# A change to a kernel

A Trainium2 kernel in Tile for eight cores. Each change is traced through the code before it is run; then its result is given, and at the end why.

## The inputs

From the reference program:

~~~python
kernel_name = 'mk_xattn_ffn_d1_seqx_r2_d8ec2c'
~~~

The reference program's inputs, by name, type and shape, before any split over the cores:

~~~text
x: bfloat16 [8, 100, 512]
ctx_1024: bfloat16 [8, 722, 512]
L0_xattn_in_proj_w: bfloat16 [1536, 512]
L0_xattn_in_proj_b: bfloat16 [1536]
L0_xattn_out_proj_w: bfloat16 [512, 512]
L0_xattn_out_proj_b: bfloat16 [512]
L0_xattn_wq: bfloat16 [512, 512]
L0_xattn_bq: bfloat16 [512]
L0_xattn_wk: bfloat16 [512, 512]
L0_xattn_bk: bfloat16 [512]
L0_xattn_wv: bfloat16 [512, 512]
L0_xattn_bv: bfloat16 [512]
L0_xattn_w1: bfloat16 [2048, 512]
L0_xattn_b1: bfloat16 [2048]
L0_xattn_w2: bfloat16 [512, 2048]
L0_xattn_b2: bfloat16 [512]
L0_xattn_g1: bfloat16 [512]
L0_xattn_be1: bfloat16 [512]
L0_xattn_g2: bfloat16 [512]
L0_xattn_be2: bfloat16 [512]
L0_xattn_g3: bfloat16 [512]
L0_xattn_be3: bfloat16 [512]
L0_ffn_Wg: bfloat16 [512, 8]
L0_ffn_w1: bfloat16 [512, 2048]
L0_ffn_w2: bfloat16 [2048, 512]
~~~

## The kernel

This version passes the check below.

~~~python
from concourse import mybir
import concourse.bass as bass
BF = mybir.dt.bfloat16
F32 = mybir.dt.float32
ACT = mybir.ActivationFunctionType
ALU = mybir.AluOpType
AX = mybir.AxisListType
T = 100
M = 722
D = 512
KD = 4
EPS = 1e-05
SCALE = 1.0 / (512.0 ** 0.5)
ALL = ("core_a", "core_b", "hbm")
GROUPS = [list(range(8))]
MB = [(b * 128, 128 if b < 5 else 82) for b in range(6)]
ROWS = [
    ("a", "in_proj_b", 12),
    ("a", "out_proj_b", 4),
    ("b", "bv", 4),
    ("b", "g1", 4),
    ("b", "be1", 4),
    ("b", "g2", 4),
    ("b", "be2", 4),
    ("c", "b2", 4),
    ("c", "g3", 4),
    ("c", "be3", 4),
]
def input_shard_spec():
    return {
        "x": (ALL, None, None),
        "ctx_1024": (ALL, None, None),
        "L0_xattn_out_proj_w": (ALL, None),
        "L0_xattn_wq": (None, ("core_a", "core_b")),
        "L0_xattn_wk": (None, "hbm"),
        "L0_xattn_wv": (ALL, None),
        "L0_xattn_w1": (ALL, None),
        "L0_xattn_b1": (ALL,),
        "L0_xattn_w2": (None, ALL),
    }
def kernel(tc, ins, outs):
    E = mybir.EngineType
    with (
        tc.sbuf_pool(name="sb", bufs=1) as sb,
        tc.psum_pool(name="ps", bufs=1) as ps,
        tc.manual_schedule(engines={E.PE, E.Pool, E.DVE, E.Activation, E.SP}),
    ):
        body(tc, ins, outs[0], sb, ps)
def body(tc, ins, out, sb, ps):
    nc = tc.nc
    V, S, G, PE, SP = nc.vector, nc.scalar, nc.gpsimd, nc.tensor, nc.sync
    def tile(shape, dt, name):
        return sb.tile(shape, dt, name=name)
    def acc(name):
        return (
            ps.tile([128, 512], F32, name=name + "A", tag="accA", bufs=1)[:, 0:256],
            ps.tile([128, 512], F32, name=name + "B", tag="accB", bufs=1)[:, 0:256],
        )
    def mm(name, dt=F32):
        return ps.tile([128, 512 if dt == F32 else 1024], dt, name=name, tag="mm", bufs=3)
    def pre(name, dt=F32):
        return ps.tile([128, 512 if dt == F32 else 1024], dt, name=name, tag="pre", bufs=2)
    def pair(p):
        return p[:, 0 : 2 * T].rearrange("p (a b) -> p a b", a=2)
    def W(nm):
        return ins["L0_xattn_" + nm]
    def after(dma, ins_):
        tc.add_manual_dep(dma.ins, ins_.ins.name, mybir.DependencyInfo(mybir.DependencyClass.Sync, mybir.DependencyReason.DATA), reason="dma order")
    ident = tile([128, 128], BF, "ident")
    G.memset(ident[:], 0.0)
    G.affine_select(out=ident[:], in_=ident[:], compare_op=ALU.not_equal, fill=1.0, base=0,
                    pattern=[[-1, 128]], channel_multiplier=1)
    warm = tile([128, 512], BF, "warm")
    V.memset(warm[:], 0.0)
    mhalf = tile([128, 1], F32, "mhalf")
    V.memset(mhalf[:], -0.5)
    ones1 = tile([1, T], BF, "ones1")
    V.memset(ones1[:], 1.0)
    x_sb = tile([T, D], BF, "x_sb")
    SP.dma_start(out=x_sb[:], in_=ins["x"].rearrange("b t d -> (b t) d"))
    inw = W("in_proj_w").rearrange("(m k p) d -> m p k d", m=3, p=128)
    wq_s = tile([128, KD, D], BF, "wq_s")
    for h in range(2):
        SP.dma_start(out=wq_s[:, 2 * h : 2 * h + 2, :], in_=inw[0][:, 2 * h : 2 * h + 2, :])
    vecs, row, nrow = {}, {}, {}
    bq_x = tile([128, KD], BF, "bq_x")
    b1_sh = tile([128, 2], BF, "b1_sh")
    def load_vecs(grp, names, eng):
        if grp not in vecs:
            n = sum(c for g, _, c in ROWS if g == grp)
            vecs[grp], nrow[grp] = tile([128, 128], BF, "vecs" + grp), n
            G.memset(vecs[grp][:], 0.0)
            r = 0
            for g, nm, c in ROWS:
                if g == grp:
                    row[nm] = (grp, r, c)
                    r += c
        for nm in names:
            _, r, c = row[nm]
            eng.dma_start(out=vecs[grp][r : r + c, :], in_=W(nm).rearrange("(r c) -> r c", c=128))
    load_vecs("a", ["in_proj_b", "out_proj_b"], SP)
    wo_sh = tile([64, D], BF, "wo_sh")
    SP.dma_start(out=wo_sh[:], in_=W("out_proj_w")[:, :])
    wv_s = tile([128, KD, D], BF, "wv_s")
    SP.dma_start(out=wv_s[:], in_=inw[2])
    wk_s = tile([128, KD, D], BF, "wk_s")
    for h in range(2):
        SP.dma_start(out=wk_s[:, :, h * 256 : (h + 1) * 256], in_=inw[1][:, :, h * 256 : (h + 1) * 256])
    wk_sh = tile([128, KD, 256], BF, "wk_sh")
    SP.dma_start(out=wk_sh[:], in_=W("wk").rearrange("(p k) d -> p k d", p=128))
    wq_c = tile([128, KD, 128], BF, "wq_c")
    SP.dma_start(out=wq_c[:], in_=W("wq").rearrange("(p k) d -> p k d", p=128))
    wv_sh = tile([64, D], BF, "wv_sh")
    SP.dma_start(out=wv_sh[:], in_=W("wv")[:, :])
    wg = tile([128, KD, 8], BF, "wg")
    dum = ps.tile([128, 512], F32, name="dum", tag="dum", bufs=1)
    def keep(n, w=512):
        for _ in range(n):
            PE.matmul(dum[:, 0:w], warm[:, 0:128], warm[:, 0:w], start=True, stop=True)
    keep(6)
    mc = tile([1, 64], BF, "mc")
    ec = tile([1, 8, 64], BF, "ec")
    m1 = [tile([128, 128], BF, "m1%d" % h) for h in range(2)]
    e1 = [tile([128, 8, 128], BF, "e1%d" % h) for h in range(2)]
    m2a = tile([128, 258], BF, "m2a")
    e2a = tile([128, 8, 258], BF, "e2a")
    m2b = tile([128, 256], BF, "m2b")
    e2b = tile([128, 8, 256], BF, "e2b")
    m3 = tile([128, KD * 256], BF, "m3")
    e3 = tile([128, 8, KD * 256], BF, "e3")
    m5 = tile([128, 2], BF, "m5")
    e5 = tile([128, 8, 2], BF, "e5")
    m4 = [tile([128, D], BF, "m4%d" % h) for h in range(2)]
    e4 = [tile([128, 8, D], BF, "e4%d" % h) for h in range(2)]
    OUT = [(0, 256), (256, 256)]
    fin = [tile([T, w], BF, "fin%d" % i) for i, (_, w) in enumerate(OUT)]
    eo = [tile([T, 8, w], BF, "eo%d" % i) for i, (_, w) in enumerate(OUT)]
    pairs = {"c": (ec, mc), "1a": (e1[0], m1[0]), "1b": (e1[1], m1[1]), "2a": (e2a, m2a), "2b": (e2b, m2b), "3": (e3, m3),
             "5": (e5, m5), "4a": (e4[0], m4[0]), "4b": (e4[1], m4[1]), "o0": (eo[0], fin[0]), "o1": (eo[1], fin[1])}
    order = list(pairs)
    with tc.collective(replica_groups=GROUPS, shared_outs=[e[:] for e, _ in pairs.values()], sems=len(pairs)) as cc:
        def bcast(nm):
            dst, src = pairs[nm]
            i = order.index(nm)
            inc = cc.remote_dma_broadcast_einops(dst[:], src[:], remote_sem=cc.sems[i], repeat="R p f -> S p R f")
            cc.wait_inc(cc.sems[i], inc, acquire=[dst[:]])
        vT_f, vT_b = {}, {}
        def load_cols(grp, f32=True):
            n = nrow[grp]
            p = mm("vps" + grp, BF)
            PE.transpose(p[:, 0:n], vecs[grp][0:n, :], ident[0:n, 0:n])
            if f32:
                vT_f[grp] = tile([128, n], F32, "vTf" + grp)
                V.tensor_copy(vT_f[grp][:], p[:, 0:n])
            vT_b[grp] = tile([128, n], BF, "vTb" + grp)
            V.tensor_copy(vT_b[grp][:], p[:, 0:n])
        def vT(nm, k):
            g, r, _ = row[nm]
            return vT_f[g][:, r + k : r + k + 1]
        def vB(nm, k):
            g, r, _ = row[nm]
            return vT_b[g][:, r + k : r + k + 1]
        def rows(p, nm, start, stop=False):
            g, r, _ = row[nm]
            for k in range(KD):
                PE.matmul(p(k), ident[:, r + k : r + k + 1].to_broadcast([128, T]), vecs[g][:, :],
                          start=start(k), stop=stop and k == KD - 1)
        def stats(srcs, nm, eps=EPS, between=None):
            st = tile([T, len(srcs), 6], F32, "st" + nm)
            mv = tile([T, 2], F32, "mv" + nm)
            rs = tile([T, 1], F32, "rs" + nm)
            for i, s in enumerate(srcs):
                V.bn_stats(st[:, i, :], s)
                if i == 0 and between:
                    between()
            V.bn_aggr(mv[:], st[:].rearrange("p a b -> p (a b)"))
            V.tensor_scalar(out=mv[:, 1:2], in0=mv[:, 1:2], scalar1=eps, scalar2=None, op0=ALU.add)
            G.tensor_tensor(out=rs[:], in0=mv[:, 1:2], in1=mhalf[0:T, :], op=ALU.pow)
            return mv, rs
        def center(srcs, mv, gain, nm):
            n = tile([T, D], BF, "n" + nm)
            for h in range(2):
                c = slice(h * 256, (h + 1) * 256)
                V.scalar_tensor_tensor(out=n[:, c], in0=srcs[h], scalar=mv[:, 0:1], in1=gain[:, c], op0=ALU.subtract, op1=ALU.mult)
            return n
        def scale_T(n, rs, nm):
            dr = tile([T, T], BF, "dr" + nm)
            V.tensor_scalar(out=dr[:], in0=ident[0:T, 0:T], scalar1=rs[:], scalar2=None, op0=ALU.mult)
            dst = tile([128, KD, T], BF, "T" + nm)
            pT = [mm("pT%s%d" % (nm, h)) for h in range(2)]
            for k in range(KD):
                PE.matmul(pT[k // 2][:, (k % 2) * T : (k % 2 + 1) * T], n[:, k * 128 : (k + 1) * 128], dr[:], start=True, stop=True)
            copy2(dst, pT[0], pT[1])
            return dst
        def gain_rows(nm, dt=BF):
            p = pre("p" + nm)
            rows(lambda k: p[0:T, k * 128 : (k + 1) * 128], nm, lambda k: k == 0, True)
            t = tile([T, D], dt, "rows_" + nm)
            S.copy(t[:], p[0:T, :])
            return t
        def copy2(dst, p0, p1):
            V.tensor_copy(dst[:, 0:2, :], pair(p0))
            S.copy(dst[:, 2:4, :], pair(p1))
        def proj_T(lhs, rhs, nm, scale, bias=None):
            dst = tile([128, KD, T], BF, nm)
            for h in range(2):
                p = mm("p%s%d" % (nm, h))
                for j in range(2):
                    o = 2 * h + j
                    for k in range(KD):
                        PE.matmul(p[:, j * T : (j + 1) * T], lhs(k, o), rhs[:, k, :], start=(k == 0), stop=(k == KD - 1))
                if bias is not None:
                    V.scalar_tensor_tensor(out=dst[:, 2 * h : 2 * h + 2, :], in0=pair(p), scalar=scale,
                                           in1=bias[:, 2 * h : 2 * h + 2].unsqueeze(2).to_broadcast([128, 2, T]),
                                           op0=ALU.mult, op1=ALU.add)
                elif h == 0:
                    V.tensor_scalar(out=dst[:, 0:2, :], in0=pair(p), scalar1=scale, scalar2=None, op0=ALU.mult)
                else:
                    S.mul(dst[:, 2:4, :], pair(p), scale)
            return dst
        mv0, rs0 = stats([x_sb[:]], "0")
        G.dma_start(out=bq_x[:], in_=W("bq").rearrange("(p k) -> p k", k=KD))
        load_vecs("b", ["bv", "g1", "be1", "g2", "be2"], G)
        wqT = tile([128, KD, D], BF, "wqT")
        def wq_T(h):
            ps_ = [mm("pwq%d%d" % (h, i), BF) for i in range(2)]
            for b in range(KD):
                for kk in range(2):
                    PE.transpose(ps_[b // 2][:, (b % 2) * 256 + kk * 128 : (b % 2) * 256 + kk * 128 + 128],
                                 wq_s[:, 2 * h + kk, b * 128 : (b + 1) * 128], ident[:])
            for i in range(2):
                dst = wqT[:, 2 * i : 2 * i + 2, h * 256 : (h + 1) * 256]
                src = ps_[i][:, 0:512].rearrange("p (a b) -> p a b", a=2)
                if i == 0:
                    V.tensor_copy(dst, src)
                else:
                    S.copy(dst, src)
        t_n = tile([T, D], BF, "t_n")
        V.tensor_scalar(out=t_n[:], in0=x_sb[:], scalar1=mv0[:, 0:1], scalar2=rs0[:], op0=ALU.subtract, op1=ALU.mult)
        wq_T(0)
        load_cols("a")
        pwo = pre("pwo", BF)
        for k in range(KD):
            PE.transpose(pwo[:, k * 64 : (k + 1) * 64], wo_sh[:, k * 128 : (k + 1) * 128], ident[0:64, 0:64])
        tT = tile([128, KD, T], BF, "tT")
        pt = [ps.tile([128, 1024], BF, name="ptT%d" % h, tag="acc" + "AB"[h], bufs=1) for h in range(2)]
        for k in range(KD):
            PE.transpose(pt[k // 2][:, (k % 2) * T : (k % 2 + 1) * T], t_n[:, k * 128 : (k + 1) * 128], ident[0:T, 0:T])
        copy2(tT, pt[0], pt[1])
        wq_T(1)
        woT = tile([128, KD, 64], BF, "woT")
        V.tensor_copy(woT[:], pwo[:, 0:256].rearrange("p (k f) -> p k f", k=KD))
        qT = proj_T(lambda k, o: wqT[:, k, o * 128 : (o + 1) * 128], tT, "qT", 1.0, vT_f["a"][:, 0:KD])
        pcr = pre("pcr")
        for k in range(KD):
            PE.matmul(pcr[0:1, 0:64], vB("in_proj_b", 8 + k), woT[:, k, :], start=(k == 0), stop=(k == KD - 1))
        V.tensor_copy(mc[:], pcr[0:1, 0:64])
        bcast("c")
        pb = pre("pb")
        for b in range(KD):
            for k in range(KD):
                PE.matmul(pb[:, b * 64 : (b + 1) * 64], wv_s[:, k, b * 128 : (b + 1) * 128], woT[:, k, :],
                          start=(k == 0), stop=(k == KD - 1))
        V.tensor_copy(m1[0][:], pb[:, 0:128])
        bcast("1a")
        m1_done = S.copy(m1[1][:], pb[:, 128:256])
        bcast("1b")
        mem = tile([128, 6, D], BF, "mem")
        ctx = ins["ctx_1024"].rearrange("b m d -> (b m) d")
        w1_sh = tile([128, 2, D], BF, "w1_sh")
        d = SP.dma_start(out=w1_sh[:], in_=W("w1").rearrange("(k p) d -> p k d", p=128))
        after(d, m1_done)
        SP.dma_start(out=mem[:, 0:3, :], in_=ctx[0:384, :].rearrange("(k p) d -> p k d", p=128))
        gT = proj_T(lambda k, o: wk_s[:, k, o * 128 : (o + 1) * 128], qT, "gT", SCALE)
        psc = mm("psc")
        for k in range(KD):
            PE.matmul(psc[0:T, 0:T], gT[:, k, :], tT[:, k, :], start=(k == 0), stop=(k == KD - 1))
        pa = pre("pa")
        for k in range(KD):
            PE.matmul(pa[:, 0:256], wq_c[:, k, :], wk_sh[:, k, :], start=(k == 0), stop=(k == KD - 1))
        for j in range(2):
            for k in range(KD):
                PE.matmul(pa[:, 256 + j : 257 + j], wk_sh[:, k, j * 128 : (j + 1) * 128], bq_x[:, k : k + 1],
                          start=(k == 0), stop=(k == KD - 1))
        ptn = pre("ptn")
        PE.matmul(ptn[0:T, :], ident[0:T, 0:T], t_n[:], start=True, stop=False)
        rows(lambda k: ptn[0:T, k * 128 : (k + 1) * 128], "out_proj_b", lambda k: False)
        nmx = tile([T, 1], F32, "nmx")
        V.tensor_reduce(out=nmx[:], in_=psc[0:T, 0:T], axis=AX.X, op=ALU.max, negate=True)
        p_sb = tile([T, T], BF, "p_sb")
        rsum = tile([T, 1], F32, "rsum")
        S.activation(out=p_sb[:], in_=psc[0:T, 0:T], func=ACT.Exp, bias=nmx[:], accum_out=rsum[:])
        m2_done = S.copy(m2a[:], pa[:, 0:258])
        bcast("2a")
        d = SP.dma_start(out=mem[:, 3:5, :], in_=ctx[384:640, :].rearrange("(k p) d -> p k d", p=128))
        after(d, m2_done)
        SP.dma_start(out=mem[0:82, 5, :], in_=ctx[640:722, :])
        w2_sh = tile([128, KD, 256], BF, "w2_sh")
        SP.dma_start(out=w2_sh[:], in_=W("w2").rearrange("(k p) d -> p k d", p=128))
        SP.dma_start(out=wg[:], in_=ins["L0_ffn_Wg"].rearrange("(k p) d -> p k d", p=128))
        SP.dma_start(out=b1_sh[:], in_=W("b1").rearrange("(j p) -> p j", p=128))
        load_vecs("c", ["b2", "g3", "be3"], SP)
        ppt = mm("ppt", BF)
        PE.transpose(ppt[0:T, 0:T], p_sb[:], ident[0:T, 0:T])
        g1r = gain_rows("g1")
        pT = tile([T, T], BF, "pT")
        V.tensor_copy(pT[:], ppt[0:T, 0:T])
        dl = tile([T, T], BF, "dl")
        V.tensor_scalar(out=dl[:], in0=ident[0:T, 0:T], scalar1=rsum[:], scalar2=None, op0=ALU.mult)
        sT = tile([128, KD, T], BF, "sT")
        pst = [mm("psT%d" % h) for h in range(2)]
        for k in range(KD):
            PE.matmul(pst[k // 2][:, (k % 2) * T : (k % 2 + 1) * T], t_n[:, k * 128 : (k + 1) * 128], pT[:], start=True, stop=True)
        PE.matmul(ptn[0:T, :], ones1[:], ec[:, :, :], start=False, stop=True)
        copy2(sT, pst[0], pst[1])
        tnb = tile([T, D], BF, "tnb")
        S.copy(tnb[:], ptn[0:T, :])
        pwv = mm("pwv", BF)
        for k in range(KD):
            PE.transpose(pwv[:, k * 64 : (k + 1) * 64], wv_sh[:, k * 128 : (k + 1) * 128], ident[0:64, 0:64])
        S.copy(m2b[:], pwv[:, 0:256])
        bcast("2b")
        el = tile([T, 1], F32, "el")
        V.tensor_scalar(out=el[:], in0=rsum[:], scalar1=EPS, scalar2=rsum[:], op0=ALU.mult, op1=ALU.mult)
        a_sa = acc("a_sa")
        def sa_part(h, ks):
            for k in ks:
                PE.matmul(a_sa[h][0:T, :], sT[:, k, :], e1[k // 2][:, 4 * h : 4 * h + 4, (k % 2) * 64 : (k % 2 + 1) * 64],
                          start=(k == 0), stop=False)
        for h in range(2):
            sa_part(h, (0, 1))
        for h in range(2):
            sa_part(h, (2, 3))
            PE.matmul(a_sa[h][0:T, :], dl[:], tnb[:, h * 256 : (h + 1) * 256], start=False, stop=True)
        memT = tile([128, KD, M], BF, "memT")
        def mem_T(part, h):
            p = pre("pmT%d%d" % (part, h), BF)
            o0 = 384 * part
            w = (384, 338)[part]
            for j in range(2):
                for b in range(3):
                    o, n = MB[3 * part + b]
                    c = j * w + b * 128
                    PE.transpose(p[:, c : c + n], mem[0:n, 3 * part + b, (2 * h + j) * 128 : (2 * h + j + 1) * 128], ident[0:n, 0:n])
            return memT[:, 2 * h : 2 * h + 2, o0 : o0 + w], p[:, 0 : 2 * w].rearrange("p (a b) -> p a b", a=2)
        pw1 = mm("pw1", BF)
        for k in range(KD):
            for j in range(2):
                PE.transpose(pw1[:, k * 256 + j * 128 : k * 256 + j * 128 + 128], w1_sh[:, j, k * 128 : (k + 1) * 128], ident[:])
        load_cols("b", False)
        sa = [a_sa[h][0:T, :] for h in range(2)]
        mv1, rs1 = stats(sa, "1", el[:])
        n1 = center(sa, mv1, g1r, "1")
        S.copy(m3[:], pw1[:])
        bcast("3")
        S.copy(*mem_T(0, 0))
        mT01 = mem_T(0, 1)
        pr = pre("pr")
        rows(lambda k: pr[0:T, k * 128 : (k + 1) * 128], "bv", lambda k: k == 0)
        rows(lambda k: pr[0:T, k * 128 : (k + 1) * 128], "be1", lambda k: False)
        x1T = scale_T(n1, rs1, "1")
        S.copy(*mT01)
        prc = mm("prc")
        for o in range(KD):
            for k in range(KD):
                PE.matmul(prc[:, o : o + 1], e2a[:, 2 * k + o // 2, (o % 2) * 128 : (o % 2) * 128 + 128], vB("be1", k),
                          start=(k == 0), stop=(k == KD - 1))
        rcs = tile([128, KD], F32, "rcs")
        V.tensor_tensor(out=rcs[:], in0=prc[:, 0:KD], in1=e2a[:, 0:2, 256:258], op=ALU.add)
        V.tensor_scalar(out=rcs[:], in0=rcs[:], scalar1=SCALE, scalar2=None, op0=ALU.mult)
        cT = proj_T(lambda k, o: e2a[:, 2 * k + o // 2, (o % 2) * 128 : (o % 2) * 128 + 128], x1T, "cT", SCALE, rcs)
        mT10, mT11 = mem_T(1, 0), mem_T(1, 1)
        for k in range(KD):
            PE.matmul(pr[0:T, k * 128 : (k + 1) * 128], x1T[:, k, :], ident[:, :], start=False, stop=(k == KD - 1))
        V.tensor_copy(*mT10)
        S.copy(*mT11)
        rb = tile([T, D], BF, "rb")
        S.copy(rb[:], pr[0:T, :])
        CH = [(0, 384), (384, 338)]
        mx = tile([T, 2], F32, "mx")
        nmx = tile([T, 2], F32, "nmx_c")
        pe = tile([T, M], BF, "pe")
        sm = tile([T, 2], F32, "sm")
        pcs = [mm("pcs%d" % c) for c in range(2)]
        def scores(c):
            o, n = CH[c]
            for k in range(KD):
                PE.matmul(pcs[c][0:T, 0:n], cT[:, k, :], memT[:, k, o : o + n], start=(k == 0), stop=(k == KD - 1))
        scores(0)
        scores(1)
        pw2 = [ps.tile([128, 1024], BF, name="pw2%d" % h, tag="acc" + "AB"[h], bufs=1) for h in range(2)]
        for hh in range(2):
            for j in range(2):
                for kk in range(2):
                    k = 2 * hh + kk
                    c = j * 256 + kk * 128
                    PE.transpose(pw2[hh][:, c : c + 128], w2_sh[:, k, j * 128 : (j + 1) * 128], ident[:])
        pb1 = pre("pb1")
        for j in range(2):
            for k in range(KD):
                PE.matmul(pb1[:, j : j + 1], m3[:, k * 256 + j * 128 : k * 256 + j * 128 + 128], vB("be2", k),
                          start=(k == 0), stop=(k == KD - 1))
        g2r = tile([T, D], BF, "rows_g2")
        pg2 = pre("pg2")
        rows(lambda k: pg2[0:T, k * 128 : (k + 1) * 128], "g2", lambda k: k == 0, True)
        V.tensor_reduce(out=nmx[:, 0:1], in_=pcs[0][0:T, 0:384], axis=AX.X, op=ALU.max, negate=True)
        S.activation(out=pe[:, 0:384], in_=pcs[0][0:T, 0:384], func=ACT.Exp, bias=nmx[:, 0:1], accum_out=sm[:, 0:1])
        S.copy(m4[0][:], pw2[0][:, 0:512])
        bcast("4a")
        V.tensor_reduce(out=mx[:, 0:1], in_=pcs[1][0:T, 0:338], axis=AX.X, op=ALU.max, negate=True)
        V.tensor_tensor(out=nmx[:, 1:2], in0=nmx[:, 0:1], in1=mx[:, 0:1], op=ALU.min)
        dm_ = tile([T, 1], F32, "dm_")
        V.tensor_tensor(out=dm_[:], in0=nmx[:, 1:2], in1=nmx[:, 0:1], op=ALU.subtract)
        a0 = tile([T, 1], F32, "a0")
        S.activation(out=pe[:, 384:722], in_=pcs[1][0:T, 0:338], func=ACT.Exp, bias=nmx[:, 1:2], accum_out=sm[:, 1:2])
        S.activation(out=a0[:], in_=dm_[:], func=ACT.Exp)
        V.tensor_tensor(out=m5[:], in0=pb1[:, 0:2], in1=b1_sh[:], op=ALU.add)
        bcast("5")
        da = tile([T, T], BF, "da")
        V.tensor_scalar(out=da[:], in0=ident[0:T, 0:T], scalar1=a0[:], scalar2=None, op0=ALU.mult)
        peT = tile([128, 6, T], BF, "peT")
        ppe = [mm("ppe%d" % c) for c in range(2)]
        for c in (1, 0):
            for j in range(3):
                o, n = MB[3 * c + j]
                PE.matmul(ppe[c][0:n, j * T : (j + 1) * T], pe[:, o : o + n], da[:] if c == 0 else ident[0:T, 0:T],
                          start=True, stop=True)
            if c == 0:
                V.tensor_copy(peT[:, 0:3, :], ppe[0][:, 0 : 3 * T].rearrange("p (a b) -> p a b", a=3))
            else:
                S.copy(peT[:, 3:5, :], ppe[1][:, 0 : 2 * T].rearrange("p (a b) -> p a b", a=2))
                S.copy(peT[0:82, 5, :], ppe[1][0:82, 2 * T : 3 * T])
        S.copy(g2r[:], pg2[0:T, :])
        m4_done = S.copy(m4[1][:], pw2[1][:, 0:512])
        bcast("4b")
        l2 = tile([T, 1], F32, "l2")
        V.scalar_tensor_tensor(out=l2[:], in0=sm[:, 0:1], scalar=a0[:], in1=sm[:, 1:2], op0=ALU.mult, op1=ALU.add)
        dl2 = tile([T, T], BF, "dl2")
        V.tensor_scalar(out=dl2[:], in0=ident[0:T, 0:T], scalar1=l2[:], scalar2=None, op0=ALU.mult)
        el2 = tile([T, 1], F32, "el2")
        f1 = tile([128, KD, 2048], BF, "f1")
        f1_src = ins["L0_ffn_w1"].rearrange("(k p) f -> p k f", p=128)
        f2 = tile([128, 16, D], BF, "f2")
        f2_src = ins["L0_ffn_w2"].rearrange("(k p) f -> p k f", p=128)
        for h in range(2):
            d = SP.dma_start(out=f1[:, :, h * 1024 : (h + 1) * 1024], in_=f1_src[:, :, h * 1024 : (h + 1) * 1024])
            after(d, m4_done)
        for h in range(2):
            for q in range(2):
                SP.dma_start(out=f2[:, q * 8 : (q + 1) * 8, h * 256 : (h + 1) * 256], in_=f2_src[:, q * 8 : (q + 1) * 8, h * 256 : (h + 1) * 256])
        a_ca = acc("a_ca")
        uT = tile([128, KD, T], BF, "uT")
        for h in range(2):
            p = mm("puT%d" % h)
            for j in range(2):
                d = 2 * h + j
                for i, b in enumerate((3, 4, 5, 0, 1, 2)):
                    o, n = MB[b]
                    PE.matmul(p[:, j * T : (j + 1) * T], mem[0:n, b, d * 128 : (d + 1) * 128], peT[0:n, b, :],
                              start=(i == 0), stop=(i == 5))
            if h == 0:
                V.tensor_copy(uT[:, 0:2, :], pair(p))
            else:
                S.copy(uT[:, 2:4, :], pair(p))
        V.tensor_scalar(out=el2[:], in0=l2[:], scalar1=EPS, scalar2=l2[:], op0=ALU.mult, op1=ALU.mult)
        for h in range(2):
            PE.matmul(a_ca[h][0:T, :], dl2[:], rb[:, h * 256 : (h + 1) * 256], start=True, stop=False)
        for h in range(2):
            for k in range(KD):
                PE.matmul(a_ca[h][0:T, :], uT[:, k, :], e2b[:, 4 * h : 4 * h + 4, k * 64 : (k + 1) * 64], start=False,
                          stop=(k == KD - 1))
        ca = [a_ca[h][0:T, :] for h in range(2)]
        mv2, rs2 = stats(ca, "2", el2[:])
        n2 = center(ca, mv2, g2r, "2")
        b1c = tile([128, 16], F32, "b1c")
        V.tensor_copy(b1c[:].rearrange("p (a b) -> p a b", a=8), e5[:, :, :])
        gb3 = gain_rows("g3", F32)
        xb = tile([T, D], F32, "xb")
        xb16 = tile([T, D], BF, "xb16")
        px = pre("pxb")
        rows(lambda k: px[0:T, k * 128 : (k + 1) * 128], "be3", lambda k: k == 0)
        PE.matmul(px[0:T, :], ident[0:T, 0:T], x_sb[:], start=False, stop=True)
        a_ff = acc("a_ff")
        keep(5)
        x2T = scale_T(n2, rs2, "2")
        sxb = tile([T, 1], F32, "sxb")
        S.activation(out=xb[:], in_=px[0:T, :], func=ACT.Identity, accum_out=sxb[:])
        nxm = tile([T, 1], F32, "nxm")
        G.tensor_scalar(out=nxm[:], in0=sxb[:], scalar1=-1.0 / D, scalar2=0.0, op0=ALU.mult, op1=ALU.add)
        G.tensor_scalar(out=xb16[:], in0=xb[:], scalar1=nxm[:], scalar2=1.0, op0=ALU.add, op1=ALU.mult)
        onesT = tile([T, 128], BF, "onesT")
        G.memset(onesT[:], 1.0)
        identn = tile([T, T], BF, "identn")
        G.tensor_scalar(out=identn[:], in0=ident[0:T, 0:T], scalar1=-1.0 / D, scalar2=0.0, op0=ALU.mult, op1=ALU.add)
        rows(lambda k: a_ff[k // 2][0:T, (k % 2) * 128 : (k % 2) * 128 + 128], "b2", lambda k: k % 2 == 0)
        rows(lambda k: a_ff[k // 2][0:T, (k % 2) * 128 : (k % 2) * 128 + 128], "be2", lambda k: False)
        def ffn_up(lhs, rhs, nm, bias, hooks={}):
            h = tile([128, 16, T], BF, "h" + nm)
            for q in range(8):
                p = mm("ph%s%d" % (nm, q))
                for j in range(2):
                    f = 2 * q + j
                    for k in range(KD):
                        PE.matmul(p[:, j * T : (j + 1) * T], lhs(k, f), rhs[:, k, :], start=(k == 0), stop=(k == KD - 1))
                if bias is None:
                    if q % 2 == 0:
                        V.tensor_scalar(out=h[:, 2 * q : 2 * q + 2, :], in0=pair(p), scalar1=0.0, scalar2=None, op0=ALU.max)
                    else:
                        S.activation(out=h[:, 2 * q : 2 * q + 2, :], in_=pair(p), func=ACT.Relu)
                else:
                    for j in range(2):
                        f = 2 * q + j
                        src = p[:, j * T : (j + 1) * T]
                        if q % 2 == 0:
                            V.tensor_scalar(out=h[:, f, :], in0=src, scalar1=bias[:, f : f + 1], scalar2=0.0, op0=ALU.add, op1=ALU.max)
                        else:
                            S.activation(out=h[:, f, :], in_=src, func=ACT.Relu, bias=bias[:, f : f + 1])
                if q in hooks:
                    hooks[q]()
            return h
        def ffn_down(dst, h, rhs, start):
            for hh in range(2):
                for f in range(16):
                    PE.matmul(dst[hh][0:T, :], h[:, f, :], rhs(f, hh), start=start and f == 0, stop=(f == 15))
        def add_x2():
            for k in range(KD):
                PE.matmul(a_ff[k // 2][0:T, (k % 2) * 128 : (k % 2) * 128 + 128], x2T[:, k, :], ident[:, :], start=False, stop=False)
        h1 = ffn_up(lambda k, f: e3[:, f // 2, k * 256 + (f % 2) * 128 : k * 256 + (f % 2) * 128 + 128], x2T, "1", b1c, {7: add_x2})
        ffn_down(a_ff, h1, lambda f, hh: e4[hh][:, f // 2, (f % 2) * 256 : (f % 2) * 256 + 256], False)
        pn = [mm("pn%d" % h) for h in range(2)]
        for k in range(KD):
            PE.matmul(pn[k // 2][:, (k % 2) * T : (k % 2 + 1) * T], xb16[:, k * 128 : (k + 1) * 128], ident[0:T, 0:T],
                      start=(k % 2 == 0), stop=False)
        keep(6)
        ff = [a_ff[h][0:T, :] for h in range(2)]
        mv3, rs3 = stats(ff, "3")
        z16 = tile([T, D], BF, "z16")
        sz = tile([T, 2], F32, "sz")
        for h in range(2):
            c = slice(h * 256, (h + 1) * 256)
            V.scalar_tensor_tensor(out=z16[:, c], in0=ff[h], scalar=mv3[:, 0:1], in1=gb3[:, c], op0=ALU.subtract, op1=ALU.mult,
                                   accum_out=sz[:, h : h + 1])
        V.tensor_tensor(out=sz[:, 0:1], in0=sz[:, 0:1], in1=sz[:, 1:2], op=ALU.add)
        dr3 = tile([T, T], BF, "dr3")
        V.tensor_scalar(out=dr3[:], in0=ident[0:T, 0:T], scalar1=rs3[:], scalar2=None, op0=ALU.mult)
        drn = tile([T, T], BF, "drn")
        S.activation(out=drn[:], in_=identn[:], func=ACT.Copy, scale=rs3[:])
        zs = tile([T, 128], BF, "zs")
        V.tensor_scalar(out=zs[:], in0=onesT[:], scalar1=sz[:, 0:1], scalar2=None, op0=ALU.mult)
        n4T = tile([128, KD, T], BF, "n4T")
        for k in range(KD):
            PE.matmul(pn[k // 2][:, (k % 2) * T : (k % 2 + 1) * T], z16[:, k * 128 : (k + 1) * 128], dr3[:], start=False, stop=False)
        for k in range(KD):
            PE.matmul(pn[k // 2][:, (k % 2) * T : (k % 2 + 1) * T], zs[:], drn[:], start=False, stop=(k % 2 == 1))
        copy2(n4T, pn[0], pn[1])
        keep(1)
        xn = tile([T, D], F32, "xn")
        plg = pre("plg")
        top = tile([T, 8], F32, "top")
        nm0 = tile([T, 1], F32, "nm0")
        ex = tile([T, 8], F32, "ex")
        es = tile([T, 1], F32, "es")
        g12 = tile([T, 2], F32, "g12")
        den = tile([T, 1], F32, "den")
        cw = tile([T, 1], F32, "cw")
        ln4 = {}
        def hook0():
            for k in range(KD):
                PE.matmul(plg[0:T, 0:8], n4T[:, k, :], wg[:, k, :], start=(k == 0), stop=(k == KD - 1))
            V.scalar_tensor_tensor(out=xn[:], in0=z16[:], scalar=rs3[:], in1=xb[:], op0=ALU.mult, op1=ALU.add)
        def hook2():
            V.max(top[:], plg[0:T, 0:8])
            ln4["mv"], ln4["rs"] = stats([xn[:]], "4")
        def hook6():
            V.tensor_scalar(out=nm0[:], in0=top[:, 0:1], scalar1=ln4["rs"][:], scalar2=-1.0, op0=ALU.mult, op1=ALU.mult)
            S.activation(out=ex[:], in_=top[:], func=ACT.Exp, bias=nm0[:], scale=ln4["rs"][:], accum_out=es[:])
        h2 = ffn_up(lambda k, f: f1[:, k, f * 128 : (f + 1) * 128], n4T, "2", None, {0: hook0, 2: hook2, 6: hook6})
        V.reciprocal(es[:], es[:])
        V.tensor_scalar(out=g12[:], in0=ex[:, 0:2], scalar1=es[:], scalar2=None, op0=ALU.mult)
        V.tensor_tensor(out=den[:], in0=g12[:, 0:1], in1=g12[:, 1:2], op=ALU.add)
        V.tensor_scalar(out=den[:], in0=den[:], scalar1=1.1920929e-07, scalar2=None, op0=ALU.max)
        V.reciprocal(den[:], den[:])
        V.tensor_scalar(out=g12[:], in0=g12[:], scalar1=den[:], scalar2=ln4["rs"][:], op0=ALU.mult, op1=ALU.mult)
        V.tensor_tensor(out=cw[:], in0=g12[:, 0:1], in1=g12[:, 1:2], op=ALU.add)
        for i, (o, w) in enumerate(OUT):
            p = mm("py%d" % i)
            for f in range(16):
                PE.matmul(p[0:T, 0:w], h2[:, f, :], f2[:, f, o : o + w], start=(f == 0), stop=(f == 15))
            V.scalar_tensor_tensor(out=fin[i][:], in0=p[0:T, 0:w], scalar=cw[:], in1=xn[:, o : o + w], op0=ALU.mult, op1=ALU.add)
            bcast("o%d" % i)
            SP.dma_start(out=out.rearrange("b t d -> t b d")[:, :, o : o + w], in_=eo[i][:])
~~~

## The check

Each version is built for the chip and then run in the instruction-level simulator with its race detector on. The run must end, and the outputs must be finite and agree with the reference within bounds. A version can fail by a data race, a semaphore race, a deadlock, NaN or inf, wrong values, a read of memory that it has not written, or a refusal by the build. The simulator fills memory that was never written with NaN and refuses most reads of bytes that still belong to an earlier tile. Tile gives a tile its slot at its first write; tiles of one tag take their slots in the order in which the code first writes them, while other ready work may be reordered; a deadlock over slots is found when the kernel is built. The race detector takes semaphore waits and drains, with what follows from them, as order. Queue order serves between TensorE's matmuls and transposes, except in the row-tile case below; on another engine it does not order a compute instruction's write after an earlier compute instruction's read, whatever the distance. It also counts as data races, when nothing orders them, two engines on one PSUM bank and 32-partition quadrant, reads included; two matmuls from different row tiles of one tiling mode into one bank and quadrant; and two Pool instructions in which different Q7 cores both read or both write the same 16 partitions, the cores being counted from each operand's start partition. A wait on an engine's compute instruction covers its earlier compute instructions. Most reads of SBUF or PSUM bytes last written under another tensor's name are refused, padding included.

## Change 1, to the kernel above

~~~diff
--- before.py
+++ after.py
@@ -113,10 +113,12 @@
     wv_sh = tile([64, D], BF, "wv_sh")
     SP.dma_start(out=wv_sh[:], in_=W("wv")[:, :])
     wg = tile([128, KD, 8], BF, "wg")
-    dum = ps.tile([128, 512], F32, name="dum", tag="dum", bufs=1)
+    def spare(nm):
+        return ps.tile([128, 512], F32, name=nm, tag="dum", bufs=1)
+    dum = {"t": spare("dum0")}
     def keep(n, w=512):
         for _ in range(n):
-            PE.matmul(dum[:, 0:w], warm[:, 0:128], warm[:, 0:w], start=True, stop=True)
+            PE.matmul(dum["t"][:, 0:w], warm[:, 0:128], warm[:, 0:w], start=True, stop=True)
     keep(6)
     mc = tile([1, 64], BF, "mc")
     ec = tile([1, 8, 64], BF, "ec")
@@ -174,8 +176,7 @@
                 if i == 0 and between:
                     between()
             V.bn_aggr(mv[:], st[:].rearrange("p a b -> p (a b)"))
-            V.tensor_scalar(out=mv[:, 1:2], in0=mv[:, 1:2], scalar1=eps, scalar2=None, op0=ALU.add)
-            G.tensor_tensor(out=rs[:], in0=mv[:, 1:2], in1=mhalf[0:T, :], op=ALU.pow)
+            G.tensor_scalar(out=rs[:], in0=mv[:, 1:2], scalar1=eps, scalar2=-0.5, op0=ALU.add, op1=ALU.pow)
             return mv, rs
         def center(srcs, mv, gain, nm):
             n = tile([T, D], BF, "n" + nm)
@@ -284,7 +285,6 @@
                           start=(k == 0), stop=(k == KD - 1))
         ptn = pre("ptn")
         PE.matmul(ptn[0:T, :], ident[0:T, 0:T], t_n[:], start=True, stop=False)
-        rows(lambda k: ptn[0:T, k * 128 : (k + 1) * 128], "out_proj_b", lambda k: False)
         nmx = tile([T, 1], F32, "nmx")
         V.tensor_reduce(out=nmx[:], in_=psc[0:T, 0:T], axis=AX.X, op=ALU.max, negate=True)
         p_sb = tile([T, T], BF, "p_sb")
@@ -302,7 +302,7 @@
         load_vecs("c", ["b2", "g3", "be3"], SP)
         ppt = mm("ppt", BF)
         PE.transpose(ppt[0:T, 0:T], p_sb[:], ident[0:T, 0:T])
-        g1r = gain_rows("g1")
+        rows(lambda k: ptn[0:T, k * 128 : (k + 1) * 128], "out_proj_b", lambda k: False)
         pT = tile([T, T], BF, "pT")
         V.tensor_copy(pT[:], ppt[0:T, 0:T])
         dl = tile([T, T], BF, "dl")
@@ -320,6 +320,7 @@
             PE.transpose(pwv[:, k * 64 : (k + 1) * 64], wv_sh[:, k * 128 : (k + 1) * 128], ident[0:64, 0:64])
         S.copy(m2b[:], pwv[:, 0:256])
         bcast("2b")
+        load_cols("b", False)
         el = tile([T, 1], F32, "el")
         V.tensor_scalar(out=el[:], in0=rsum[:], scalar1=EPS, scalar2=rsum[:], op0=ALU.mult, op1=ALU.mult)
         a_sa = acc("a_sa")
@@ -347,7 +348,7 @@
         for k in range(KD):
             for j in range(2):
                 PE.transpose(pw1[:, k * 256 + j * 128 : k * 256 + j * 128 + 128], w1_sh[:, j, k * 128 : (k + 1) * 128], ident[:])
-        load_cols("b", False)
+        g1r = gain_rows("g1")
         sa = [a_sa[h][0:T, :] for h in range(2)]
         mv1, rs1 = stats(sa, "1", el[:])
         n1 = center(sa, mv1, g1r, "1")
@@ -355,7 +356,7 @@
         bcast("3")
         S.copy(*mem_T(0, 0))
         mT01 = mem_T(0, 1)
-        pr = pre("pr")
+        pr = spare("pr")
         rows(lambda k: pr[0:T, k * 128 : (k + 1) * 128], "bv", lambda k: k == 0)
         rows(lambda k: pr[0:T, k * 128 : (k + 1) * 128], "be1", lambda k: False)
         x1T = scale_T(n1, rs1, "1")
@@ -376,6 +377,7 @@
         S.copy(*mT11)
         rb = tile([T, D], BF, "rb")
         S.copy(rb[:], pr[0:T, :])
+        dum["t"] = spare("dum1")
         CH = [(0, 384), (384, 338)]
         mx = tile([T, 2], F32, "mx")
         nmx = tile([T, 2], F32, "nmx_c")
@@ -450,30 +452,33 @@
                 SP.dma_start(out=f2[:, q * 8 : (q + 1) * 8, h * 256 : (h + 1) * 256], in_=f2_src[:, q * 8 : (q + 1) * 8, h * 256 : (h + 1) * 256])
         a_ca = acc("a_ca")
         uT = tile([128, KD, T], BF, "uT")
-        for h in range(2):
-            p = mm("puT%d" % h)
+        put = [mm("puT%d" % h) for h in range(2)]
+        def u_part(h, bs):
             for j in range(2):
                 d = 2 * h + j
-                for i, b in enumerate((3, 4, 5, 0, 1, 2)):
+                for b in bs:
                     o, n = MB[b]
-                    PE.matmul(p[:, j * T : (j + 1) * T], mem[0:n, b, d * 128 : (d + 1) * 128], peT[0:n, b, :],
-                              start=(i == 0), stop=(i == 5))
-            if h == 0:
-                V.tensor_copy(uT[:, 0:2, :], pair(p))
-            else:
-                S.copy(uT[:, 2:4, :], pair(p))
+                    PE.matmul(put[h][:, j * T : (j + 1) * T], mem[0:n, b, d * 128 : (d + 1) * 128], peT[0:n, b, :],
+                              start=(j == 0 and b == 3), stop=(b == 2))
+        for h in range(2):
+            u_part(h, (3, 4, 5))
+        for h in range(2):
+            u_part(h, (0, 1, 2))
+        copy2(uT, put[0], put[1])
         V.tensor_scalar(out=el2[:], in0=l2[:], scalar1=EPS, scalar2=l2[:], op0=ALU.mult, op1=ALU.mult)
-        for h in range(2):
-            PE.matmul(a_ca[h][0:T, :], dl2[:], rb[:, h * 256 : (h + 1) * 256], start=True, stop=False)
-        for h in range(2):
-            for k in range(KD):
-                PE.matmul(a_ca[h][0:T, :], uT[:, k, :], e2b[:, 4 * h : 4 * h + 4, k * 64 : (k + 1) * 64], start=False,
-                          stop=(k == KD - 1))
+        def ca_part(h, ks):
+            for k in ks:
+                PE.matmul(a_ca[h][0:T, :], uT[:, k, :], e2b[:, 4 * h : 4 * h + 4, k * 64 : (k + 1) * 64], start=(k == 0),
+                          stop=False)
+        for h in range(2):
+            ca_part(h, (0, 1))
+        for h in range(2):
+            ca_part(h, (2, 3))
+            PE.matmul(a_ca[h][0:T, :], dl2[:], rb[:, h * 256 : (h + 1) * 256], start=False, stop=True)
         ca = [a_ca[h][0:T, :] for h in range(2)]
         mv2, rs2 = stats(ca, "2", el2[:])
         n2 = center(ca, mv2, g2r, "2")
         b1c = tile([128, 16], F32, "b1c")
-        V.tensor_copy(b1c[:].rearrange("p (a b) -> p a b", a=8), e5[:, :, :])
         gb3 = gain_rows("g3", F32)
         xb = tile([T, D], F32, "xb")
         xb16 = tile([T, D], BF, "xb16")
@@ -483,6 +488,7 @@
         a_ff = acc("a_ff")
         keep(5)
         x2T = scale_T(n2, rs2, "2")
+        V.tensor_copy(b1c[:].rearrange("p (a b) -> p a b", a=8), e5[:, :, :])
         sxb = tile([T, 1], F32, "sxb")
         S.activation(out=xb[:], in_=px[0:T, :], func=ACT.Identity, accum_out=sxb[:])
         nxm = tile([T, 1], F32, "nxm")
~~~

### Trace

1. The diff in order.
   - `spare(nm)` makes [128,512] F32 tiles on tag `dum`, one slot; `keep` goes through `dum["t"]`.
   - `stats`: the V add plus G pow against `mhalf` becomes one G `tensor_scalar` (add, pow).
   - The `out_proj_b` rows into `ptn` move after the `ppt` transpose, where `gain_rows("g1")` stood.
   - `load_cols("b", False)` moves up, after `bcast("2b")`; tag `mm`.
   - `gain_rows("g1")` moves down, after `pw1`; tag `pre`.
   - `pr` moves from tag `pre` to tag `dum`; `dum["t"]` becomes `dum1` after the `rb` copy.
   - The `puT` tiles are both allocated first; `u_part` runs blocks 3,4,5 for both halves, then 0,1,2.
   - `a_ca`: `uT` matmuls come first, the `dl2` matmul last.
   - The `b1c` copy moves after `scale_T(n2, ...)`.

2. Can the one slot of `dum` deadlock? First writes in PE order are `dum0` at `keep(6)`, `pr` at `rows(... "bv" ...)`, and `dum1` at `keep(5)`. No `keep` lies between the first and the `pr` rows, so `dum0` has no later accessor. The last access to `pr` is `S.copy(rb[:], pr[0:T, :])`, printed before `dum["t"] = spare("dum1")`. That copy waits only for the x1T matmuls and earlier ACT work, never for `keep(5)`. The chain has no cycle, and Tile puts the wait before the first `dum1` matmul.

3. Are the values in `pr` right after the junk in that bank? `rows(..., "bv", lambda k: k == 0)` starts at columns 0..127 with first_mm, which on the Trainium skill's PSUM page clears the bits of the whole 2 KiB bank over the written quadrants. Rows k=1,2,3 then overwrite columns 128..511; `be1` and x1T accumulate. 100 partitions touch four quadrants, all cleared. The result is correct.

4. `G.tensor_scalar(out=rs[:], in0=mv[:, 1:2], scalar1=eps, scalar2=-0.5, op0=ALU.add, op1=ALU.pow)`. Is it legal on Pool? All operands are SBUF F32, [100,1], start partition 0. `eps` is a float for "0", "3", "4" and `el[:]` or `el2[:]` for "1", "2". A pointer first scalar with an immediate second already appears on G in the `xb16` line, and pow on G in the old line. The value is (var+eps)^-0.5, as before. Does anyone read the old eps-added `mv[:, 1:2]`? Later lines read only `mv[:, 0:1]`. `el` is written by V before `stats(sa, "1", el[:])`, and `el2` before `stats(ca, "2", ...)`. `mhalf` is now merely unread. Pool cores serve the same partitions in every operand, all starting at 0.

5. `ptn`: the start matmul with `t_n` covers all 512 columns; the four row matmuls add with start False; the `ones1` matmul comes after `pst` with stop. The moved rows still stand before `ones1`, so the sum in `tnb` is unchanged. `vecs["a"]` was loaded and zero-filled long before. `ptn` stays live until the `tnb` copy, as it did.

6. Slots of `pre`, two: pa, ptn, pg1, pmT00, pmT01, pmT10, pmT11. pa is freed by the `m2a` copy, so pg1 has a slot. pmT00 takes ptn's slot after the `tnb` copy. pmT01 takes pg1's after the `g1r` copy. ACT order is tnb, m2b, g1r, m3, mem_T(0,0), `x1T`'s second half, mT01. Could the g1r copy wait for something behind it on ACT? Its matmuls on PE follow the `sa` matmuls and `pw1`, which need `tnb`, `e1` and `w1_sh`; all of these come from work ahead of it. pmT10 gets pmT00's slot, pmT11 gets pmT01's after `S.copy(*mT01)`, which precedes. `g1r` is written before `center` reads it. Closed.

7. Slots of `mm`, three: psc, ppt, pst0, pst1, pwv, vpsb, pw1. psc is freed by the Exp, ppt by the `pT` copy, pst0 and pst1 by `copy2`, each earlier on V or ACT than anything waiting on vpsb. vpsb takes a slot that those copies free; its V copy into `vT_b["b"]` stands before `el`. The transpose reads `vecs["b"]` rows 0..19, memset and then filled by the G queue DMAs at the start. `vB("be1")` and `vB("be2")` read later. No cycle.

8. `u_part` by hand. h=0, first trip: j=0, b=3 has start True and clears the bits of put0's bank; b=4, 5 add. j=1, b=3 has start False on columns 100..199, whose bits are clear, so it overwrites; b=4, 5 add. Half 1 does the same in put1, another bank. Second trip: j=0, b=0,1,2 add with stop at b=2; j=1 likewise. Does the stop on j=0 spoil j=1? The same page states that last_mm behaves as flag 0. No second start clears a partial sum: this matters because both columns now stay open together, and the condition `j == 0 and b == 3` is what keeps it correct. Each of the 200 columns gets six terms. `mem[0:82, 5, :]` and `peT[0:82, 5, :]` are both written, n=82.

9. Both `put` tiles live at once take two of three `mm` slots. Before them are ppe1 then ppe0, freed by the `peT` copies on ACT and V, which precede `copy2(uT, ...)` and need no `put`. The first three-block trips read peT 3..5 from ACT; the second reads 0..2 from V. `copy2` reads put0 on V and put1 on ACT, separate banks, after all PE writes.

10. `ca_part`: for each h, k=0 starts over columns 0..255 of its own bank; k=1, then k=2,3 and `dl2` add. The rhs `e2b[:, 4*h:4*h+4, k*64:...]` is 4×64=256 wide, and the slice of `rb` is 256 wide. Slots accA and accB were `pw2`, released by the two `m4` copies. The sum is the same, with only its order changed. `dl2` and `rb` are written well before.

11. `b1c` is still written before `ffn_up` "1" reads `bias[:, f : f + 1]`; `e5` is acquired by `bcast("5")`. On V it merely follows the scale_T copy. SBUF growth is nil, and PSUM tags still number accA, accB, mm×3, pre×2, dum: eight banks.

12. No fault found. The riskiest access is the interleaved accumulation of two column ranges in one put bank, closed by `start=(j == 0 and b == 3)`; next is `dum1` after `pr`, closed by the `rb` copy standing earlier. The forecast is that the version passes.

Verdict before the run: it passes the check (chance of passing: 88 in 100).

### Result

The version was refused by the build.

~~~text
AssertionError: tensor_scalar on nc.gpsimd: op0=add and op1=pow must each be one of bypass, add, subtract, mult, max, min, is_equal, is_gt, is_ge, is_le, is_lt, the Pool engine's TENSOR_SCALAR op set (neuron-cc: NCC_IXCG966 "Instruction engine check failed (Pool)"; a bit-vector op pair is a Vector-engine-only form there, NCC_IBIR766). not_equal and the bit-vector ops run on nc.vector.tensor_scalar; divide, pow, mod and abs_max on neither engine's tensor_scalar
~~~

## Trying a fix

The message refuses a `tensor_scalar` on `nc.gpsimd` with op0=add and op1=pow: pow is outside the Pool TENSOR_SCALAR set, and it is not allowed on `nc.vector.tensor_scalar` either. The only such pair is in `stats`, where the change merged the V add and the Pool `tensor_tensor` into `G.tensor_scalar(... scalar2=-0.5, op0=ALU.add, op1=ALU.pow)`. Step 4 took pow in the old `tensor_tensor` and a pointer scalar in the `xb16` line as proof of the merged form; neither shows it. The repair can supply the power through `tensor_tensor` with `mhalf`, and the eps add through a legal pair. Add with mult by 1.0 is the pair that `xb16` uses, so the add can stay on Pool as the change intended. The other `G.tensor_scalar` calls use only mult and add.

~~~diff
--- before.py
+++ after.py
@@ -177,5 +177,6 @@
                     between()
             V.bn_aggr(mv[:], st[:].rearrange("p a b -> p (a b)"))
-            G.tensor_scalar(out=rs[:], in0=mv[:, 1:2], scalar1=eps, scalar2=-0.5, op0=ALU.add, op1=ALU.pow)
+            G.tensor_scalar(out=rs[:], in0=mv[:, 1:2], scalar1=eps, scalar2=1.0, op0=ALU.add, op1=ALU.mult)
+            G.tensor_tensor(out=rs[:], in0=rs[:], in1=mhalf[0:T, :], op=ALU.pow)
             return mv, rs
         def center(srcs, mv, gain, nm):
~~~

Add and mult are both in the printed set, and pow returns to the instruction that passed before. The value stays (var + eps)^-0.5. The new risk is a Pool read after a Pool write on `rs`, in place; Tile orders it as it does `nxm` before `xb16`, and all operands start at partition 0. The refusal came before simulation, so a slot or accumulation fault elsewhere could still show, though the recount of dum, pre, mm and the `put` banks closes. Chance of passing: 88 in 100.

The patched version stopped with an error in the simulator.

~~~text
concourse.bass_interp.WorkerFailure: Worker process crashed during simulation: 1 (exit code 1), 2 (exit code 1), 3 (exit code 1), 4 (exit code 1), 5 (exit code 1), 6 (exit code 1), 7 (exit code 1), 8 (exit code 1)
Worker 1 raised RuntimeError: I-634: start=False matmul into puT0_617 outside an open accumulation group in that PSUM bank (none started, already stopped, or the data belongs to another group): missing start=True?
(The other workers' errors are in this exception's `raised`, and on stderr.)
~~~

### A second try, on top of the first

The build refusal is gone, so the first cause and patch held; it hid a second fault. The message names a start=False matmul into `puT0` with no open accumulation group in that bank, and offers "already stopped" as one reading. In `u_part`, `stop=(b == 2)` stops once per column range. For h=0 the first trip opens one group at j=0, b=3 and leaves both ranges in it. In the second trip j=0, b=2 stops that group; j=1, b=0 then adds with start=False. Step 8 weighed last_mm on the chip, where it acts as flag 0, but the check follows the group. The split into two trips with this stop set it off. The repair must supply one stop, on the bank's last matmul, j=1, b=2; a second start would clear bits that j=0 needs. The `pn` lines already use this form, and `ptn`, `pr` and `a_ca` stop once, last.

~~~diff
--- before.py
+++ after.py
@@ -461,5 +461,5 @@
                     o, n = MB[b]
                     PE.matmul(put[h][:, j * T : (j + 1) * T], mem[0:n, b, d * 128 : (d + 1) * 128], peT[0:n, b, :],
-                              start=(j == 0 and b == 3), stop=(b == 2))
+                              start=(j == 0 and b == 3), stop=(j == 1 and b == 2))
         for h in range(2):
             u_part(h, (3, 4, 5))
~~~

Each `put` bank now has one start, ten matmuls without flags and one stop, on the twelfth, after which `copy2` reads it. The j=1, b=3 matmul finds cleared bits and overwrites, as the second range of `pn` does in the passing kernel. The new patch brings no new access or slot. The remaining risk lies after this point: the `a_ca` order, the moved `b1c` copy and `dum1`, none of which shows a fault on recount. Chance of passing: 91 in 100.

The patched version passed the check.

The pass confirms both edits together: a legal pair before the pow, and one stop in each `put` bank; the patched version was not run on a chip. The first patch cures the build's refusal; the second satisfies the simulator's group rule. On trn2 the moved stop alone should change no value, since last_mm has no observed effect, so the second patch only quiets the check. The first try said that the recount of the `put` banks closes; that was false, because it missed the early stop. V stays free of the eps add, but Pool's single instruction becomes two. No hunk was tested alone.

## Why change 1 failed

The build decides the first fault: each engine's `tensor_scalar` has its own op set, and the message puts `pow` in neither. The earlier `stats` was protected because its pow stood in a Pool `tensor_tensor` with `mhalf`. The first call, `stats([x_sb[:]], "0")`, already breaks the rule.

The simulator decides the second: in this kernel a start=False matmul needs an open group in its PSUM bank, and a stop closes that group. The Trainium skill's PSUM page gives last_mm no effect on the bits, so the chip's flags do not supply this rule. The earlier loop was protected because each `j` opened and closed its own group, with `start=(i == 0), stop=(i == 5)`, before the next range began. In the two-trip form both ranges share one group, which has to stay open until the last matmul in the bank.

On a chip. The build refuses this version, so no program exists and nothing reaches a chip.

The trace in hindsight. Step 4 failed. It asked whether the new Pool `tensor_scalar` is legal and answered with two lines that do not cover it: the `xb16` line shows `add` then `mult` on G, and the old line shows `pow` only under `tensor_tensor`. Support for an op in one instruction was carried over to another.

Step 8 failed too. It was right that last_mm acts as flag 0 on the chip, but it took that as the answer for the check, whose groups end at a stop. The passing kernel gave the pattern in its `pn` lines: two column ranges in one bank, one start at the first matmul and one stop at the last.

Step 12 inherited both errors: its "No fault found" is false. It named the `put` banks as the greatest risk, but held them closed by the start condition alone and did not weigh the stop.

The printed code also gave a warning about pow: the passing kernel filled a whole tile, `V.memset(mhalf[:], -0.5)`, and spent a V `tensor_scalar` plus a G `tensor_tensor` on what one instruction would do. In the printed kernel no `tensor_scalar`, on V or G, uses `pow`. That suggests the limit but does not prove it; the op set itself has to be known.

The slot orders of steps 2, 6, 7 and 9 hold in the patched version, which passed.

To carry over. When a change fuses two instructions into one `tensor_scalar`, on Pool or on Vector, check each op against that instruction's own set for that engine; `pow` accepted in `tensor_tensor` on Pool does not make it legal in `tensor_scalar`. When column ranges share one accumulation group in a PSUM bank, give the bank one start on its first matmul and one stop on its last.
